# A change to a kernel

A Trainium2 kernel in raw Bass. Each change is traced through the code before it is run; then its result is given, and at the end why.

## The inputs

From the reference program:

~~~python
kernel_name = 'mk_decoder_preln_d2_seqx_r4_7cac3d'
~~~

The reference program's inputs, by name, type and shape:

~~~text
x: float32 [2, 1024, 256]
ctx_1024: float32 [2, 77, 256]
fside_BxSxS2_0: float32 [2, 1024, 77]
L0_attn_in_proj_w: float32 [1024, 256]
L0_attn_conv_w: float32 [512, 1, 4]
L0_attn_conv_b: float32 [512]
L0_attn_x_proj_w: float32 [48, 512]
L0_attn_dt_proj_w: float32 [512, 16]
L0_attn_dt_proj_b: float32 [512]
L0_attn_A_log: float32 [512, 16]
L0_attn_D: float32 [512]
L0_attn_out_proj_w: float32 [256, 512]
L0_xattn_Wq: float32 [256, 256]
L0_xattn_bq: float32 [256]
L0_xattn_Wk: float32 [256, 256]
L0_xattn_bk: float32 [256]
L0_xattn_Wv: float32 [256, 256]
L0_xattn_bv: float32 [256]
L0_xattn_Wo: float32 [256, 256]
L0_xattn_bo: float32 [256]
L0_xattn_distance_scaling: float32 []
L0_ffn_wg: float32 [256, 8]
L0_ffn_w1: float32 [8, 256, 1024]
L0_ffn_w2: float32 [8, 1024, 256]
L1_attn_ln1_g: float32 [256]
L1_attn_ln1_b: float32 [256]
L1_attn_ln2_g: float32 [256]
L1_attn_ln2_b: float32 [256]
L1_attn_ln3_g: float32 [256]
L1_attn_ln3_b: float32 [256]
L1_attn_w_pot: float32 [256, 2]
L1_attn_b_pot: float32 [2]
L1_attn_w_bk: float32 [2, 256]
L1_attn_b_bk: float32 [256]
L1_attn_w_qkv: float32 [256, 1536]
L1_attn_b_qkv: float32 [1536]
L1_attn_w_out: float32 [512, 256]
L1_attn_b_out: float32 [256]
L1_attn_w_ff1: float32 [256, 1024]
L1_attn_b_ff1: float32 [1024]
L1_attn_w_ff2: float32 [1024, 256]
L1_attn_b_ff2: float32 [256]
L1_xattn_Wq: float32 [256, 256]
L1_xattn_bq: float32 [256]
L1_xattn_Wk: float32 [256, 256]
L1_xattn_bk: float32 [256]
L1_xattn_Wv: float32 [256, 256]
L1_xattn_bv: float32 [256]
L1_xattn_Wo: float32 [256, 256]
L1_xattn_bo: float32 [256]
L1_ffn_gate_w: float32 [8, 256]
L1_ffn_w1: float32 [8, 1024, 256]
L1_ffn_w2: float32 [8, 256, 1024]
L1_ffn_w3: float32 [8, 1024, 256]
~~~

## The kernel

This version passes the check below. Parts that the changes do not touch are left out, as marked.

~~~python
from contextlib import ExitStack
import concourse.bass as bass
from concourse import mybir
from concourse.bass import ds
ALU = mybir.AluOpType
ACT = mybir.ActivationFunctionType
F32 = mybir.dt.float32
BF16 = mybir.dt.bfloat16
F32R = mybir.dt.float32r
U32 = mybir.dt.uint32
AX_X = mybir.AxisListType.X
P = 128
B, S, D = 2, 1024, 256
T = B * S
NT = T // P
TB = S // P
KD = D // P
# ... lines 18 to 20 left out
        self.eng, self.sem, self.n, self.base, self.k = eng, sem, 0, None, 0
# ... lines 22 to 35 left out
    def enter(self, i, per):
        self.base, self.k, self.per = i * per + self.n, 0, per
    def leave(self, trips):
        assert self.k == self.per, (self.k, self.per)
        self.base, self.n = None, self.n + trips * self.per
class LayerNorm:
    def __init__(self, g, ctx, name, src, dst, dstT, banks, gain=None, bias=None, split=None, stats=None, arrived=None):
        nc = g.nc
        self.g, self.src, self.dst, self.dstT, self.banks = g, src, dst, dstT, banks
        self.gain, self.bias, self.split = gain, bias, split
        sem = g.semaphores(name + "_")
        self.chain, self.var_ready, self.std_ready = sem("chain"), sem("var_ready"), sem("std_ready")
        self.xn_ready, self.tp_ready, self.xt_ready = sem("xn_ready"), sem("tp_ready"), sem("xt_ready")
# ... lines 49 to 51 left out
        sb = lambda n, s: ctx.enter_context(nc.sbuf_tensor(f"{name}_{n}", s, F32))
        self.arrived = arrived
        self.given = stats is not None
        self.stats = stats if self.given else sb("stats", [P, NT, 6])
# ... lines 56 to 59 left out
        ch = Chain(dve, self.chain)
# ... lines 61 to 99 left out
        bank = self.banks[t % len(self.banks)]
# ... lines 101 to 118 left out
        bank = self.banks[t % len(self.banks)]
# ... lines 120 to 129 left out
        self.x_stats = None
# ... lines 131 to 135 left out
    def keep_stats(self, dve, stats, rows, updated, t):
        if t:
            dve.wait_ge(updated, t)
            dve.bn_stats(stats[:, t - 1, :], rows[:, t - 1, :])
# ... lines 140 to 148 left out
    sb = lambda n, s, dt=F32: ctx.enter_context(nc.sbuf_tensor(n, s, dt))
    g.X = sb("X", [P, NT, D])
    g.XTr = same_place(nc, "XTr", [P, KD, T], F32R)
    g.XT = sb("XT", [P, KD, T])
    g.ident = sb("ident", [P, P])
    g.upper = sb("upper", [P, P])
    g.ones = sb("ones", [P, P])
    g.stats = sb("x_stats", [P, NT, 6])
    g.eps = sb("eps", [P, 2])
    g.ps = ctx.enter_context(nc.psum_tensor("ps", [P, 8, 512], F32))
    g.PS = [g.ps[:, i, :] for i in range(8)]
# ... lines 160 to 178 left out
DI, NS, DC, R = 512, 16, 4, 16
# ... lines 180 to 183 left out
TC = W // P
NU = NS * CI
UR, HR, YR, AR, CR = 2, 8, 8, 6, 2
# ... lines 187 to 191 left out
def mamba(g, a):
    nc = g.nc
    PS = g.PS
    with ExitStack() as ctx:
        sb = lambda n, s, dt=F32: ctx.enter_context(nc.sbuf_tensor(n, s, dt))
        sem = g.semaphores("m_")
# ... lines 198 to 206 left out
        XN = sb("m_XN", [P, TC, D])
# ... lines 208 to 215 left out
        BT = sb("BT", [P, 2, TC, NS])
        ZT = sb("ZT", [P, TC, DI])
        GD = sb("GD", [P, TC, CI, P])
        CB = sb("CB", [P, CR, 4, W])
# ... lines 220 to 223 left out
        HL = sb("HL", [P, NS, CI])
# ... lines 225 to 228 left out
        rstd_ready, xn_ready = sem("rstd_ready"), sem("xn_ready")
# ... lines 230 to 247 left out
        with nc.Block() as block:
# ... lines 249 to 443 left out
                def keep_rows(k):
                    act.wait_ge(xp_full, k + 1)
                    if k == 0:
                        act.wait_ge(ones_ready, 1)
                    if k:
                        act.wait_ge(c_saved, 16 * k)
                    act.activation(XP[0:2 * NS + R, :], PS[6][0:2 * NS + R, :], ACT.Copy).then_inc(xp_ready, 1)
# ... lines 451 to 673 left out
            def _(pool):
                ch, sums = Chain(pool, edge_step), Chain(pool, sum_step)
# ... lines 676 to 728 left out
NH, HD, SK = 16, 16, 77
HALF = NH // 2
HW = HALF * SK
# ... lines 732 to 740 stand in the diff
    with ExitStack() as ctx:
        sb = lambda n, s, dt=F32: ctx.enter_context(nc.sbuf_tensor(pre + n, s, dt))
        sem = g.semaphores(pre)
        wq, wk, wv, wo = (sb(n, [P, KD, D]) for n in ("wq", "wk", "wv", "wo"))
        bq, bk = sb("bq", [P, KD]), sb("bk", [P, KD])
        bv, bo = sb("bv", [P, D]), sb("bo", [P, D])
# ... lines 747 to 753 stand in the diff
        PN = sb("PN", [P, 2, NH, SK])
        PT = sb("PT", [P, 2, 2, NCH, P])
        OT = sb("OT", [P, 2, D])
        zeros = sb("zeros", [P, NCH * P])
        if sparse:
            SC = sb("SC", [P, NT, NH, SK])
            Z8 = sb("Z8", [P, NT * NH, 8])
            reset = sb("reset", [P, NT * NH, 8])
            W8, CS = (QT[:, k, :].rearrange("p (r e) -> p r e", e=8) for k in range(2))
            T8 = g.XT[:, 0, :].rearrange("p (r e) -> p r e", e=8)
            rank = sb("rank", [P, 8])
# ... lines 765 to 770 stand in the diff
        else:
            LB = sb("LB", [P, NT, SK])
            scaling = sb("scaling", [P, 2])
            SC = sb("SC", [P, 2, NH, SK])
            mx, sm, rs = sb("mx", [P, 2, NH]), sb("sm", [P, 2, NH]), sb("rs", [P, 2, NH])
# ... lines 776 to 782 stand in the diff
        v_ready, vs_ready, v_stored, vbd_ready = sem("v_ready"), sem("vs_ready"), sem("v_stored"), sem("vbd_ready")
# ... lines 784 to 799 stand in the diff
            return ps[:, bank0:bank0 + 4, 0:HW // 2]
# ... lines 801 to 811 stand in the diff
                        sp.dma_start(VD[b, h].rearrange("(q w) -> q w", w=NCH * P), zeros[:, :]).then_inc(vz, 16)
                sp.wait_ge(vz, 16 * 2 * B)
                sp.wait_ge(vs_ready, B)
                step = SK * P + HD
                for b in range(B):
                    for h in range(2):
                        dst = VD[b, h, 0:HALF * step].rearrange("(h x) -> h x", x=step)[:, 0:SK * P]
                        dst = dst.rearrange("h (s c) -> s h c", c=P)[:, :, 0:HD]
                        sp.dma_start(dst, VS[0:SK, b, h * P:(h + 1) * P].rearrange("s (h d) -> s h d", d=HD)).then_inc(v_stored, 16)
                sp.wait_ge(v_stored, 16 * 2 * B)
# ... lines 822 to 825 left out
            def _(pool):
                pool.memset(zeros[:, :], 0.0).then_inc(hm, 1)
                pool.memset(hmask[:, :], 1.0).then_inc(hm, 1)
                pool.wait_ge(hm, 2)
                pool.affine_select(out=hmask[:, :], in_=hmask[:, :], compare_op=ALU.is_ge, fill=0.0,
                                   base=0, pattern=[[-HD, HALF]], channel_multiplier=1).then_inc(hm, 1)
                pool.wait_ge(hm, 3)
                pool.affine_select(out=hmask[:, :], in_=hmask[:, :], compare_op=ALU.is_ge, fill=0.0,
                                   base=HD - 1, pattern=[[HD, HALF]], channel_multiplier=-1).then_inc(hm, 1)
                if sparse:
                    pool.memset(reset[:, :, :], 1.0).then_inc(hm, 1)
                    pool.iota(rank[:, :], pattern=[[1, 8]], base=1, channel_multiplier=0,
# ... lines 838 to 869 stand in the diff
                    pe.wait_ge(ln.xt_ready, 4 * (j + 1))
                    for f in range(KD):
# ... lines 872 to 874 left out
                        for kd in range(KD):
                            ins = pe.matmul(PS[4 + k % 2][:, :], wq[:, kd, f * P:(f + 1) * P], g.XT[:, kd, j * 512:(j + 1) * 512],
# ... lines 877 to 931 stand in the diff
                        pe.wait_ge(kbd_ready, 2 * B)
                        pe.wait_ge(vs_ready, B)
                        pe.wait_ge(ln.xt_ready, NT)
                        pe.wait_ge(q_used, KD)
# ... lines 936 to 944 stand in the diff
                        if score_bank(i) == score_bank(i - 1):
# ... lines 946 to 986 stand in the diff
                    act.wait_ge(sc_ready, i + 1)
                    act.activation(SC[:, i, :, :].rearrange("p (q h) s -> p q (h s)", q=4), score_view(score_bank(i)),
                                   ACT.Copy).then_inc(sc_copied, 1)
                for j in range(T // 512):
                    for f in range(KD):
                        act.wait_ge(q_ready, KD * j + f + 1)
                        act.activation(QT[:, f, j * 512:(j + 1) * 512], PS[4 + (KD * j + f) % 2][:, :], ACT.Identity,
                                       bias=bq[:, f:f + 1], scale=HD ** -0.5).then_inc(q_used, 1)
                    if sparse:
                        copy_scores(j)
# ... lines 997 to 1045 stand in the diff
                        dve.wait_ge(sc_copied, i + 1)
# ... lines 1047 to 1057 stand in the diff
                        ch.add(dve.tensor_tensor(t8, w8, rank[:, :].unsqueeze(1).to_broadcast([P, n, 8]), ALU.mult))
                        ch.sync()
                        ch(dve.scalar_tensor_tensor(flat(t8), flat(t8), 1.0, flat(cs), ALU.add, ALU.subtract))
                        ch(dve.tensor_scalar(flat(t8), flat(t8), 0.0, None, ALU.is_gt))
                        ch.add(dve.tensor_reduce(cnt[:, R], t8, AX_X, ALU.add))
                        ch.add(dve.tensor_tensor(w8, w8, t8, ALU.mult))
                        ch.sync()
                        ch.add(dve.tensor_reduce(th[:, R], w8, AX_X, ALU.add))
                        ch.add(dve.reciprocal(rcnt[:, R], cnt[:, R]))
                        ch.add(dve.memset(top[:, :], 0.0))
                        ch.sync()
# ... lines 1069 to 1082 stand in the diff
                                    dve.drain()
                                    dve.tensor_scalar(nt_g, nt_d, 0.0, None, ALU.is_gt)
                                    dve.tensor_scalar(nt_d, nt_d, 0.0, None, ALU.max)
                                    dve.drain()
                                    dve.tensor_reduce(nt_c[:, :], nt_g, AX_X, ALU.add)
                                    dve.tensor_reduce(nt_f[:, :], nt_d, AX_X, ALU.add)
                                    dve.drain()
                                    dve.reciprocal(nt_c[:, :], nt_c[:, :])
                                    dve.drain()
                                    dve.scalar_tensor_tensor(nt_f[:, :], nt_f[:, :], -1.0, nt_c[:, :], ALU.add, ALU.mult)
# ... lines 1093 to 1165 stand in the diff
    attention(g, a, "a1_", True)
E = 8
F = 1024
FC = F // P
CAP = T // E
CB = CAP // P
NTE = NT * E
BIG = float(1 << 20)
class Router:
# ... lines 1175 to 1177 left out
        sb = lambda n, s, dt=F32: ctx.enter_context(nc.sbuf_tensor(pre + "r_" + n, s, dt))
        sem = g.semaphores(pre + "r_")
        self.sb = sb
        self.wg = sb("wg", [P, KD, E])
        self.L, self.EX, self.A1, self.A2 = (sb(n, [P, NT, E]) for n in ("L", "EX", "A1", "A2"))
        self.TOT, self.CUM, self.first = (sb(n, [P, E, NT]) for n in ("TOT", "CUM", "first"))
# ... lines 1184 to 1211 left out
    def row(self, x):
# ... lines 1213 to 1228 left out
def ffn0(g, a):
    nc, PS = g.nc, g.PS
    with ExitStack() as ctx:
        sb = lambda n, s, dt=F32: ctx.enter_context(nc.sbuf_tensor("f0_" + n, s, dt))
        sem = g.semaphores("f0_")
        WR = 2
        w1, w2 = sb("w1", [P, WR, KD, F]), sb("w2", [P, WR, FC, D])
        XN = sb("XN", [P, NT, D])
        rt = Router(g, ctx, "f0_")
        gate, low, loc, slot, keep, gk, t1 = (sb(n, [P, NT]) for n in ("gate", "low", "loc", "slot", "keep", "gk", "t1"))
        NB, HALF = E * CB, FC // 2
# ... lines 1240 to 1246 left out
        kept = g.XT[:, :, :].rearrange("p k n -> p (k n)").rearrange("p (b d) -> p b d", d=D)
# ... lines 1248 to 1253 left out
        ln = LayerNorm(g, ctx, "f0_ln", g.X, XN, g.XT, PS[0:4], stats=g.x_stats)
# ... lines 1255 to 1527 left out
    g.x_stats = g.stats
MB = 2 * T // P + E - 1
KEPT = 16
def ffn1(g, a):
    nc, PS = g.nc, g.PS
    I32 = mybir.dt.int32
    with ExitStack() as ctx:
        sb = lambda n, s, dt=F32: ctx.enter_context(nc.sbuf_tensor("f1_" + n, s, dt))
        sem = g.semaphores("f1_")
        WSZ = 2 * KD * F + FC * D
# ... lines 1538 to 1540 left out
        XN = sb("XN", [P, NT, D])
# ... lines 1542 to 1557 left out
        DI = sb("DI", [P, 4, D])
        kept = g.XT[:, :, :].rearrange("p k n -> p (k n)").rearrange("p (b d) -> p b d", d=D)
# ... lines 1560 to 1570 left out
        ln = LayerNorm(g, ctx, "f1_ln", g.X, XN, g.XT, PS[0:4], stats=g.x_stats)
# ... lines 1572 to 1652 left out
                def load(p):
                    if p < 3 * E:
                        pool.dma_start(stage[:, p % 3, :], a[WPARTS[p % 3]][p // 3]).then_inc(w_loaded[p % 3], 16)
# ... lines 1656 to 1804 left out
                def rows(k):
                    act.wait_ge(dtp_ready, k + 1)
                    act.activation(DIT[:, 0, k % 2, :, :], PS[6][:, 0:D].rearrange("p (k n) -> p k n", k=KD), ACT.Copy).then_inc(dit_ready, 1)
# ... lines 1808 to 1969 left out
        g.x_stats = g.stats
class MixerWeights:
    def __init__(self, g, ctx):
        sb = lambda n, s, dt=F32: ctx.enter_context(g.nc.sbuf_tensor("mix_" + n, s, dt))
# ... lines 1974 to 1979 left out
        room = self.QK[:, :, :, :].rearrange("p s f n -> p (s f n)")
# ... lines 1981 to 1994 left out
    for dst, name in names:
        src = a[name]
# ... lines 1997 to 2005 left out
            self.sp = sb("sp", [P, 5, CL + NT])
# ... lines 2007 to 2020 left out
def mixer_core(g, a, Hrow, XN, x, POT, w, halves):
    nc, PS, ps = g.nc, g.PS, g.ps
    NP = PAIRS
    NQ = 2 * PAIRS * P
    with ExitStack() as ctx:
        sb = lambda n, s, dt=F32: ctx.enter_context(nc.sbuf_tensor("h_" + n, s, dt))
        sem = g.semaphores("h_")
# ... lines 2028 to 2051 left out
        CH, Dn, DD, nDi, sp, CT, tm, mx, rc = x.CH, x.Dn, x.DD, x.nDi, x.sp, x.CT, x.tm, x.mx, x.rc
# ... lines 2053 to 2055 left out
        loaded, w_loaded, late_loaded = sem("loaded"), sem("w_loaded"), sem("late_loaded")
        chain, act_chain, pool_chain = sem("chain"), sem("act_chain"), sem("pool_chain")
        var0_ready, std0_ready, var1_ready, std1_ready = sem("var0_ready"), sem("std0_ready"), sem("var1_ready"), sem("std1_ready")
        xn_ready, tp_ready, xt_ready = sem("xn_ready"), sem("tp_ready"), sem("xt_ready")
# ... lines 2060 to 2065 left out
        ones_ready, mm_ready, q_loaded, ia_ready, a0_loaded, aa_ready, b2_loaded, gg_ready, gr_loaded = (
            sem(n) for n in ("ones_ready", "mm_ready", "q_loaded", "ia_ready", "a0_loaded", "aa_ready", "b2_loaded", "gg_ready", "gr_loaded"))
        lc_ready, lb_ready, lc_copied, eb_ready, lag_ready, ks_in, dm_out, dm_ready = (
            sem(n) for n in ("lc_ready", "lb_ready", "lc_copied", "eb_ready", "lag_ready", "ks_in", "dm_out", "dm_ready"))
# ... lines 2070 to 2073 left out
        bo_added, ws_clear = sem("bo_added"), sem("ws_clear")
        qk_ready, qk_used, v_ready, vv_ready = (sem(n) for n in ("qk_ready", "qk_used", "v_ready", "vv_ready"))
        kt_ready, ks_ready, s_ready, pt_ready, qs_ready = (sem(n) for n in ("kt_ready", "ks_ready", "s_ready", "pt_ready", "qs_ready"))
        o_ready, hb_ready, kv_ready, ws_ready, y_ready, y_used, hbl_ready = (
            sem(n) for n in ("o_ready", "hb_ready", "kv_ready", "ws_ready", "y_ready", "y_used", "hbl_ready"))
# ... lines 2079 to 2083 left out
        ALL, W_ALL, U_ALL = 16 * len(names), 16 * len(w.first()), 16 * len(w.second())
# ... lines 2085 to 2266 left out
                def project(t):
                    pe.wait_ge(hbl_ready, t + 1)
                    pe.wait_ge(ks_ready, min(t + 2, NT))
                    if t == NT - 1:
                        pe.wait_ge(y_used, t)
                    for q in range(NP):
                        ins = products(pe, PS[3][:, 0:D], HB[:, 0, t % 2, q, :], HB[:, 1, t % 2, q, :], h_out[:, q, :], l_out[:, q, :],
                                       q == 0, q == NP - 1)
                    ins.then_inc(y_ready, 1)
                def scores(t):
                    r, tt = (t // GT) % 2, t % GT
                    pe.wait_ge(qk_used, 8 * (t // GT + 1))
                    if t >= 1:
                        pe.wait_ge(pt_ready, t)
                    else:
                        pe.wait_ge(f_used, NT)
                    for h in range(2 * NP):
                        q, lo_ = h // 2, HDW * (h % 2)
                        ins = pe.matmul(PS[4 + h % 2][:, q * P:(q + 1) * P], QK[lo_:lo_ + HDW, r, NP + q, tt * P:(tt + 1) * P],
                                        QK[lo_:lo_ + HDW, r, q, tt * P:(tt + 1) * P], start=True, stop=True)
                    ins.then_inc(s_ready, 1)
# ... lines 2288 to 2673 left out
                def add_out(t):
                    dve.wait_ge(bo_added, t + 1)
                    dve.wait_ge(y_ready, t + 1)
                    dve.tensor_tensor(Hrow[:, t, :], Hrow[:, t, :], PS[3][:, 0:D], ALU.add).then_inc(y_used, 1)
                    dve.wait_ge(y_used, t + 1)
                    dve.bn_stats(h_stats[:, t, :], Hrow[:, t, :]).then_inc(stats_ready, 1)
                    dve.wait_ge(stats_ready, t + 1)
                    dve.bn_aggr(mv3[:, t, :], h_stats[:, t, :]).then_inc(var_ready, 1)
# ... lines 2682 to 2707 left out
def gelu_ffn(g, a, Hrow, w, halves):
    nc, PS = g.nc, g.PS
    with ExitStack() as ctx:
        sb = lambda n, s, dt=F32: ctx.enter_context(nc.sbuf_tensor("g_" + n, s, dt))
        sem = g.semaphores("g_")
        bf1, bf2, h1, l1, h2, l2 = w.bf1, w.bf2, w.h1, w.l1, w.h2, w.l2
        hi, lo = halves
        GN = 256
# ... lines 2716 to 2718 left out
        sums = sem("sums")
# ... lines 2720 to 2802 left out
def lay_out(i):
    import numpy as np
    c = np.ascontiguousarray
    def rows(w):
        return c(w.reshape(-1, P, w.shape[1]).transpose(1, 0, 2))
    def cols(v):
        return c(v.reshape(-1, P).T)
    xp = i["L0_attn_x_proj_w"]
    bc = xp[R:]
    d = {
# ... lines 2813 to 2819 left out
        "m_skip": cols(i["L0_attn_D"]),
        "m_A_log": rows(i["L0_attn_A_log"]),
    }
    ctxT = i["ctx_1024"].reshape(B * SK, KD, P).transpose(2, 1, 0)
# ... lines 2824 to 2834 stand in the diff
    d["f0_wg"] = rows(i["L0_ffn_wg"])
    d["f0_w1"], d["f0_w2"] = experts(i["L0_ffn_w1"]), experts(i["L0_ffn_w2"])
    d["f1_wg"] = rows(i["L1_ffn_gate_w"].T)
# ... lines 2838 to 2840 left out
    lay = "L1_attn_"
# ... lines 2842 to 2846 left out
    bq = i[lay + "b_qkv"]
# ... lines 2848 to 2856 left out
def kernel(**inputs):
# ... lines 2858 to 2864 left out
    rows = r.results[0]["out_rows"]
    return np.ascontiguousarray(rows.transpose(1, 0, 2)).reshape(B, S, D)
~~~

## The check

Each version is built for the chip and then run in the instruction-level simulator with its race detector on. The run must end, and the outputs must be finite and agree with the reference within bounds. A version can fail by a data race, a semaphore race, a deadlock, NaN or inf, wrong values, a read of memory that it has not written, or a refusal by the build. The simulator fills memory that was never written with NaN and refuses most reads of bytes that still belong to an earlier tile.

## Change 1, to the kernel above

~~~diff
--- before.py
+++ after.py
@@ -732,9 +732,9 @@
 NCH = -(-HW // P)
 LASTW = HW - (NCH - 1) * P
 NEWTON = 24
-LATE = 3
-TURN = NT // 2 - 2
-OUT = 384
+FIRST = 9
+PW = 2 * SK
+G4 = 4
 def attention(g, a, pre, sparse):
     nc = g.nc
     ps, PS = g.ps, g.PS
@@ -747,7 +747,8 @@
         ctxT = sb("ctxT", [P, KD, B * SK])
         KT = sb("KT", [P, KD, B * SK])
         hmask = sb("hmask", [P, HALF])
-        KBD = sb("KBD", [P, 2, B, HALF, SK])
+        pmask = sb("pmask", [P, 2])
+        KBD = sb("KBD", [P, KD, B, 2, SK])
         VS = sb("VS", [P, B, D])
         VBD = sb("VBD", [P, B, 2, NCH, P])
         QT = sb("QT", [P, KD, T])
@@ -765,6 +766,7 @@
             cnt, rcnt, th = sb("cnt", [P, NT * NH]), sb("rcnt", [P, NT * NH]), sb("th", [P, NT * NH])
             top = sb("top", [P, 2])
             topw, topi = sb("topw", [1, 1]), sb("topi", [1, 1], mybir.dt.int32)
+            told = sb("told", [1, 1])
             nt_d, nt_g = (g.XT[:, k, 0:NH * SK].rearrange("p (h s) -> p h s", h=NH) for k in (1, 0))
             nt_f, nt_c = sb("nt_f", [P, NH]), sb("nt_c", [P, NH])
             XN = SC[:, 0:4, :, :].rearrange("p a h s -> p (a h s)")[:, 0:NT * D].rearrange("p (t d) -> p t d", d=D)
@@ -776,7 +778,9 @@
             xn_room = sb("xn", [P, NT, D])
             XN = xn_room[:, :, :]
         VD = nc.dram_tensor(pre + "values", (B, 2, NCH * P * P), F32).ap()
-        loaded, hm, vz = sem("loaded"), sem("hm"), sem("vz")
+        k_loaded, q_loaded, v_loaded, o_loaded, b_loaded = (
+            sem("k_loaded"), sem("q_loaded"), sem("v_loaded"), sem("o_loaded"), sem("b_loaded"))
+        hm, vz, mask_ready = sem("hm"), sem("vz"), sem("mask_ready")
         ln = LayerNorm(g, ctx, pre + "ln", g.X, XN, g.XT, PS[0:4], stats=g.x_stats)
         bo_added = sem("bo_added")
         k_ready, kt_ready, kbd_ready = sem("k_ready"), sem("kt_ready"), sem("kbd_ready")
@@ -784,16 +788,16 @@
         q_ready, q_used, bq_scaled = sem("q_ready"), sem("q_used"), sem("bq_scaled")
         sc_ready, sc_used, sc_copied = sem("sc_ready"), sem("sc_used"), sem("sc_copied")
         chain, act_chain = sem("chain"), sem("act_chain")
-        sub_ready, e_ready, rs_ready, pn_ready = sem("sub_ready"), sem("e_ready"), sem("rs_ready"), sem("pn_ready")
-        tpa_ready, pta_ready, ot_ready, otc_ready, o_ready, x_ready = (
-            sem("tpa_ready"), sem("pta_ready"), sem("ot_ready"), sem("otc_ready"), sem("o_ready"), sem("x_ready"))
-        top_ready, topt_ready, lb_ready = sem("top_ready"), sem("topt_ready"), sem("lb_ready")
-        names = [(wq[:, :, :], pre + "wq"), (wk[:, :, :], pre + "wk"), (wv[:, :, :], pre + "wv"), (wo[:, :, :], pre + "wo"),
-                 (bq[:, :], pre + "bq"), (bk[:, :], pre + "bk"), (ctxT[:, :, :], "ctxT"),
-                 (bv[:, :], pre + "bv"), (bo[:, :], pre + "bo")]
-        if not sparse:
-            names += [(LB[:, :, :], "dist"), (scaling[:, 0:1], "scaling")]
-        ALL = 16 * len(names)
+        mx_ready, sub_ready, e_ready, rs_ready, pn_ready = (
+            sem("mx_ready"), sem("sub_ready"), sem("e_ready"), sem("rs_ready"), sem("pn_ready"))
+        tpa_ready, pta_ready, ot_ready, otc_ready, o_ready = (
+            sem("tpa_ready"), sem("pta_ready"), sem("ot_ready"), sem("otc_ready"), sem("o_ready"))
+        x_kept, x_ready = sem("x_kept"), sem("x_ready")
+        top_ready, topt_ready, th_ready, lb_ready = sem("top_ready"), sem("topt_ready"), sem("th_ready"), sem("lb_ready")
+        kept = FIRST if sparse else NT
+        groups = ((0, FIRST), (FIRST, NT))
+        def room(i):
+            return 0 if sparse and i % 2 else 4
         def score_bank(i):
             return 4 * (i % 2) if sparse and i >= T // 512 else 0
         def score_view(bank0):
@@ -801,11 +805,23 @@
         with nc.Block() as block:
             @block.sync
             def _(sp):
-                for dst, name in names:
+                def load(dst, name, landed):
                     src = a[name]
                     if dst.shape[0] == P and src.shape[0] == 1:
                         src = src.to_broadcast([P, src.shape[1]])
-                    sp.dma_start(dst, src).then_inc(loaded, 16)
+                    sp.dma_start(dst, src).then_inc(landed, 16)
+                load(wk[:, :, :], pre + "wk", k_loaded)
+                load(ctxT[:, :, :], "ctxT", k_loaded)
+                load(bk[:, :], pre + "bk", k_loaded)
+                load(wv[:, :, :], pre + "wv", v_loaded)
+                load(wq[:, :, :], pre + "wq", q_loaded)
+                load(bq[:, :], pre + "bq", q_loaded)
+                load(bv[:, :], pre + "bv", v_loaded)
+                if not sparse:
+                    load(scaling[:, 0:1], "scaling", b_loaded)
+                    load(LB[:, :, :], "dist", b_loaded)
+                load(wo[:, :, :], pre + "wo", o_loaded)
+                load(bo[:, :], pre + "bo", o_loaded)
                 sp.wait_ge(hm, 1)
                 for b in range(B):
                     for h in range(2):
@@ -838,32 +854,50 @@
                               allow_small_or_imprecise_dtypes=True).then_inc(hm, 1)
                     pool.wait_ge(hm, 6)
                     pool.memset(reset[:, :, 0:1], 0.0).then_inc(hm, 1)
-                pool.wait_ge(loaded, ALL)
-                with pool.Fori(0, NT) as i:
-                    pool.wait_ge(ln.xn_ready, i + 1)
-                    row = g.X[:, ds(i, 1), :].rearrange("p a d -> p (a d)")
-                    pool.tensor_tensor(row, row, bo[:, :], ALU.add).then_inc(bo_added, 1)
-                if not sparse:
-                    with pool.Fori(0, NT // 2) as j:
-                        for u in range(2):
-                            pool.wait_ge(rs_ready, 2 * j + u + 1)
-                            pool.tensor_tensor(PN[:, u, :, :], PN[:, u, :, :],
-                                               rs[:, u, :].unsqueeze(2).to_broadcast([P, NH, SK]),
-                                               ALU.mult).then_inc(pn_ready, 1)
+                pool.wait_ge(o_loaded, 32)
+                pool.wait_ge(ln.xn_ready, NT)
+                for j in range(4):
+                    rows = g.X[:, 4 * j:4 * j + 4, :]
+                    pool.tensor_tensor(rows, rows, bo[:, :].unsqueeze(1).to_broadcast([P, 4, D]), ALU.add).then_inc(bo_added, 1)
+                def subtract(n):
+                    pool.wait_ge(mx_ready, n + 1)
+                    pool.tensor_tensor(SC[:, n % 2, :, :], SC[:, n % 2, :, :],
+                                       mx[:, n % 2, :].unsqueeze(2).to_broadcast([P, NH, SK]), ALU.subtract).then_inc(sub_ready, 1)
+                def scale(n):
+                    pool.wait_ge(rs_ready, n + 1)
+                    pool.tensor_tensor(PN[:, n % 2, :, :], PN[:, n % 2, :, :],
+                                       rs[:, n % 2, :].unsqueeze(2).to_broadcast([P, NH, SK]), ALU.mult).then_inc(pn_ready, 1)
+                if sparse:
+                    for k, (first, last) in enumerate(groups):
+                        pool.wait_ge(th_ready, k + 1)
+                        for i in range(first, last):
+                            if i >= 2:
+                                pool.wait_ge(tpa_ready, 3 * (i - 1))
+                            pool.tensor_tensor(PN[:, i % 2, :, :], SC[:, i, :, :],
+                                               th[:, i * NH:(i + 1) * NH].unsqueeze(2).to_broadcast([P, NH, SK]),
+                                               ALU.subtract).then_inc(pn_ready, 1)
+                else:
+                    for n in range(NT + 1):
+                        if n < NT:
+                            subtract(n)
+                        if n >= 1:
+                            scale(n - 1)
             @block.tensor
             def _(pe):
-                pe.wait_ge(loaded, ALL)
+                pe.wait_ge(k_loaded, 48)
                 for k in range(KD):
                     for kd in range(KD):
                         ins = pe.matmul(PS[4 + k][:, 0:B * SK], wk[:, kd, k * P:(k + 1) * P], ctxT[:, kd, :],
                                         start=(kd == 0), stop=(kd == KD - 1))
                     ins.then_inc(k_ready, 1)
+                pe.wait_ge(v_loaded, 32)
                 for b in range(B):
                     for kd in range(KD):
                         ins = pe.matmul(PS[6 + b][0:SK, 0:D], ctxT[:, kd, b * SK:(b + 1) * SK], wv[:, kd, :],
                                         start=(kd == 0), stop=(kd == KD - 1))
                     ins.then_inc(v_ready, 1)
                 ln.pe(pe)
+                pe.wait_ge(q_loaded, 32)
                 def queries(j):
                     if j == 0:
                         pe.wait_ge(kt_ready, KD)
@@ -877,55 +911,60 @@
                                             start=(kd == 0), stop=(kd == KD - 1))
                         ins.then_inc(q_ready, 1)
                 def scores(i):
-                    for q in range(4):
-                        half, hh = q // 2, q % 2
-                        ins = pe.matmul(PS[q + score_bank(i)][:, 0:HW // 2], QT[:, half, i * P:(i + 1) * P],
-                                        KBD[:, half, i // TB, 4 * hh:4 * hh + 4, :].rearrange("p h s -> p (h s)"),
-                                        start=True, stop=True)
-                    return ins
-                def project(i):
-                    pe.wait_ge(otc_ready, i + 1)
-                    for c in range(2):
-                        for h in range(2):
-                            ins = pe.matmul(PS[2 + c][:, OUT:OUT + P], OT[:, i % 2, h * P:(h + 1) * P], wo[:, h, c * P:(c + 1) * P],
-                                            start=(h == 0), stop=(h == 1))
-                    return ins
-                def round_(n):
-                    if n >= 1:
-                        pe.wait_ge(sc_used, n)
-                    if n < NT:
-                        ins = scores(n)
-                    if n >= 4:
-                        ins = project(n - 4)
+                    bank0 = score_bank(i)
+                    for k in range(KD):
+                        for r in range(G4):
+                            e = slice(32 * r, 32 * r + 32)
+                            ins = pe.matmul(PS[bank0 + r][:, k * PW:(k + 1) * PW], QT[e, k, i * P:(i + 1) * P],
+                                            KBD[e, k, i // TB, :, :].rearrange("p h s -> p (h s)"), start=True, stop=True)
                     ins.then_inc(sc_ready, 1)
                 def transpose_weights(i):
                     pe.wait_ge(pn_ready, i + 1)
                     weights = PN[:, i % 2, :, :].rearrange("p h s -> p (h s)")
+                    before = i - 2 if sparse else i - 1
                     for h in range(2):
-                        if i >= 1:
-                            pe.wait_ge(pta_ready, 3 * (i - 1) + h + 1)
+                        if before >= 0:
+                            pe.wait_ge(pta_ready, 3 * before + h + 1)
                         for m in range(NCH - 1):
-                            ins = pe.transpose(PS[4 + h][:, m * P:(m + 1) * P], weights[:, h * HW + m * P:h * HW + (m + 1) * P],
+                            ins = pe.transpose(PS[room(i) + h][:, m * P:(m + 1) * P], weights[:, h * HW + m * P:h * HW + (m + 1) * P],
                                                g.ident[:, :])
                         ins.then_inc(tpa_ready, 1)
-                    if i >= 1:
-                        pe.wait_ge(pta_ready, 3 * i)
+                    if before >= 0:
+                        pe.wait_ge(pta_ready, 3 * before + 3)
                     for h in range(2):
-                        ins = pe.transpose(PS[6][0:LASTW, h * P:(h + 1) * P], weights[:, (h + 1) * HW - LASTW:(h + 1) * HW],
+                        ins = pe.transpose(PS[room(i) + 2][0:LASTW, h * P:(h + 1) * P], weights[:, (h + 1) * HW - LASTW:(h + 1) * HW],
                                            g.ident[:, :])
                     ins.then_inc(tpa_ready, 1)
                 def weigh_values(i):
                     if i == 0:
                         pe.wait_ge(vbd_ready, 16 * 2 * B)
-                    if i >= 1:
-                        pe.wait_ge(otc_ready, i)
+                    before = i - 2 if sparse else i - 1
+                    if before >= kept:
+                        pe.wait_ge(x_ready, before - kept + 1)
+                    elif before >= 0:
+                        pe.wait_ge(x_kept, before + 1)
                     pe.wait_ge(pta_ready, 3 * (i + 1))
                     for h in range(2):
-                        for m in range(NCH):
-                            w = P if m < NCH - 1 else LASTW
-                            ins = pe.matmul(PS[7][:, h * P:(h + 1) * P], VBD[0:w, i // TB, h, m, :], PT[0:w, i % 2, h, m, :],
-                                            start=(m == 0), stop=(m == NCH - 1))
+                        for step in range(2):
+                            for r in range(G4):
+                                m = r + step
+                                w = P if m < NCH - 1 else LASTW
+                                c = slice(32 * r, 32 * r + 32)
+                                ins = pe.matmul(PS[room(i) + 3][c, h * P:(h + 1) * P], VBD[0:w, i // TB, h, m, c],
+                                                PT[0:w, i % 2, h, m, :], start=(step == 0), stop=(step == 1))
                     ins.then_inc(ot_ready, 1)
+                def project(i):
+                    out = PS[room(i) + 3][:, D:2 * D]
+                    if i == 0:
+                        pe.wait_ge(o_loaded, 32)
+                        pe.wait_ge(bo_added, 4)
+                    pe.wait_ge(otc_ready, i + 1)
+                    if i < kept:
+                        pe.matmul(out, g.ident[:, :], g.X[:, i, :], start=True, stop=False)
+                    for h in range(2):
+                        ins = pe.matmul(out, OT[:, i % 2, h * P:(h + 1) * P], wo[:, h, :],
+                                        start=(h == 0 and i >= kept), stop=(h == 1))
+                    ins.then_inc(o_ready, 1)
                 for j in range(T // 512):
                     queries(j)
                     if j == 0:
@@ -936,9 +975,11 @@
                     if sparse:
                         if j >= 1:
                             pe.wait_ge(sc_copied, j)
-                        scores(j).then_inc(sc_ready, 1)
-                    elif j < 2:
-                        round_(j)
+                        scores(j)
+                    elif j < 3:
+                        if j >= 1:
+                            pe.wait_ge(sc_used, j)
+                        scores(j)
                 pe.wait_ge(q_used, KD * (T // 512))
                 if sparse:
                     for i in range(T // 512, NT):
@@ -946,41 +987,46 @@
                             pe.wait_ge(sc_copied, i)
                         else:
                             pe.wait_ge(sc_copied, i - 1)
-                        scores(i).then_inc(sc_ready, 1)
+                        scores(i)
                     pe.wait_ge(sc_copied, NT)
-                def turn_top(half):
-                    pe.wait_ge(top_ready, half + 1)
-                    pe.transpose(PS[0][0:2, 0:P], top[:, :], g.ident[:, :]).then_inc(topt_ready, 1)
-                for i in range(NT + 2):
-                    if sparse and i == 0:
-                        turn_top(0)
-                    if not sparse:
-                        round_(i + 2)
-                    elif i >= 2:
-                        if i >= 3:
-                            pe.wait_ge(x_ready, i - 2)
-                        project(i - 2).then_inc(o_ready, 1)
-                        if i == TURN:
-                            turn_top(1)
-                    if 1 <= i <= NT:
-                        weigh_values(i - 1)
-                    if i < NT:
-                        transpose_weights(i)
+                    for k, (first, last) in enumerate(groups):
+                        pe.wait_ge(top_ready, k + 1)
+                        pe.transpose(PS[0][0:2, 0:P], top[:, :], g.ident[:, :]).then_inc(topt_ready, 1)
+                        for n in range(first, last + 2):
+                            if n < last:
+                                transpose_weights(n)
+                            if first <= n - 1 < last:
+                                weigh_values(n - 1)
+                            if first <= n - 2 < last:
+                                project(n - 2)
+                else:
+                    for n in range(2, NT + 3):
+                        if n >= 3:
+                            weigh_values(n - 3)
+                        if n + 1 < NT:
+                            pe.wait_ge(sc_used, n + 1)
+                            scores(n + 1)
+                        if n >= 3:
+                            project(n - 3)
+                        if n - 2 < NT:
+                            transpose_weights(n - 2)
             @block.scalar
             def _(act):
                 ln.act_std(act)
-                act.wait_ge(loaded, ALL)
                 ch = Chain(act, act_chain)
+                act.wait_ge(k_loaded, 48)
+                for k in range(KD):
+                    act.wait_ge(k_ready, k + 1)
+                    act.activation(KT[:, k, :], PS[4 + k][:, 0:B * SK], ACT.Identity, bias=bk[:, k:k + 1]).then_inc(kt_ready, 1)
+                act.wait_ge(q_loaded, 32)
+                act.activation(bq[:, :], bq[:, :], ACT.Copy, scale=HD ** -0.5).then_inc(bq_scaled, 1)
                 if not sparse:
+                    act.wait_ge(b_loaded, 32)
                     ch.add(act.activation(LB[:, :, :], LB[:, :, :], ACT.Ln, bias=g.eps[:, 1:2]))
                     ch.add(act.activation(scaling[:, 1:2], scaling[:, 0:1], ACT.Abs))
                     ch.sync()
                     ch(act.mul(scaling[:, 1:2], scaling[:, 1:2], -1.0))
                     act.activation(LB[:, :, :], LB[:, :, :], ACT.Copy, scale=scaling[:, 1:2]).then_inc(lb_ready, 1)
-                act.activation(bq[:, :], bq[:, :], ACT.Copy, scale=HD ** -0.5).then_inc(bq_scaled, 1)
-                for k in range(KD):
-                    act.wait_ge(k_ready, k + 1)
-                    act.activation(KT[:, k, :], PS[4 + k][:, 0:B * SK], ACT.Identity, bias=bk[:, k:k + 1]).then_inc(kt_ready, 1)
                 ln.act_transposed(act)
                 act.wait_ge(bq_scaled, 1)
                 def copy_scores(i):
@@ -997,49 +1043,60 @@
                 if sparse:
                     for i in range(T // 512, NT):
                         copy_scores(i)
-                def out_steps(i, u):
+                def turned(i):
                     fn = ACT.Relu if sparse else ACT.Copy
                     for h in range(2):
                         act.wait_ge(tpa_ready, 3 * i + h + 1)
-                        act.activation(PT[:, u, h, 0:NCH - 1, :], PS[4 + h][:, :].rearrange("p (m n) -> p m n", n=P),
+                        act.activation(PT[:, i % 2, h, 0:NCH - 1, :], PS[room(i) + h][:, :].rearrange("p (m n) -> p m n", n=P),
                                        fn).then_inc(pta_ready, 1)
                     act.wait_ge(tpa_ready, 3 * i + 3)
-                    act.activation(PT[0:LASTW, u, :, NCH - 1, :], PS[6][0:LASTW, 0:2 * P].rearrange("p (h n) -> p h n", h=2),
-                                   fn).then_inc(pta_ready, 1)
-                def exponentials(i, u):
+                    act.activation(PT[0:LASTW, i % 2, :, NCH - 1, :],
+                                   PS[room(i) + 2][0:LASTW, 0:2 * P].rearrange("p (h n) -> p h n", h=2), fn).then_inc(pta_ready, 1)
+                def exponentials(i):
                     act.wait_ge(sub_ready, i + 1)
-                    act.activation(PN[:, u, :, :], SC[:, u, :, :], ACT.Exp).then_inc(e_ready, 1)
-                def outputs(i, u):
+                    act.activation(PN[:, i % 2, :, :], SC[:, i % 2, :, :], ACT.Exp).then_inc(e_ready, 1)
+                def outputs(i):
+                    if i >= 2:
+                        act.wait_ge(o_ready, i - 1)
                     act.wait_ge(ot_ready, i + 1)
-                    act.activation(OT[:, u, :], PS[7][:, 0:D], ACT.Copy).then_inc(otc_ready, 1)
-                if not sparse:
-                    exponentials(0, 0)
-                    exponentials(1, 1)
-                out_steps(0, 0)
-                with act.Fori(0, NT // 2 - 1) as j:
-                    for u in range(2):
-                        i = 2 * j + u
-                        if not sparse:
-                            exponentials(i + 2, u)
-                        outputs(i, u)
-                        out_steps(i + 1, 1 - u)
-                outputs(NT - 2, 0)
-                out_steps(NT - 1, 1)
-                outputs(NT - 1, 1)
+                    act.activation(OT[:, i % 2, :], PS[room(i) + 3][:, 0:D], ACT.Copy).then_inc(otc_ready, 1)
+                def keep_rows(i):
+                    act.wait_ge(o_ready, i + 1)
+                    act.activation(g.X[:, i, :], PS[room(i) + 3][:, D:2 * D], ACT.Copy).then_inc(x_kept, 1)
+                if sparse:
+                    for first, last in groups:
+                        for n in range(first, last + 2):
+                            if n < last:
+                                turned(n)
+                            if first <= n - 1 < last:
+                                outputs(n - 1)
+                            if first <= n - 2 < min(last, kept):
+                                keep_rows(n - 2)
+                else:
+                    for n in range(1, NT + 3):
+                        if n <= NT:
+                            exponentials(n - 1)
+                        if n >= 3:
+                            outputs(n - 3)
+                            keep_rows(n - 3)
+                        if 0 <= n - 2 < NT:
+                            turned(n - 2)
             @block.vector
             def _(dve):
                 ch = Chain(dve, chain)
                 ln.dve(dve)
-                dve.wait_ge(loaded, ALL)
                 dve.wait_ge(hm, 4)
+                dve.tensor_reduce(pmask[:, :], hmask[:, :].rearrange("p (g e) -> p e g", e=2), AX_X, ALU.add).then_inc(mask_ready, 1)
+                dve.wait_ge(v_loaded, 32)
                 for b in range(B):
                     dve.wait_ge(v_ready, b + 1)
                     dve.tensor_tensor(VS[0:SK, b, :], PS[6 + b][0:SK, 0:D], bv[0:SK, :], ALU.add).then_inc(vs_ready, 1)
-                for h in range(2):
+                dve.wait_ge(mask_ready, 1)
+                for h in range(KD):
                     for b in range(B):
                         dve.wait_ge(kt_ready, h + 1)
-                        dve.tensor_tensor(KBD[:, h, b, :, :], KT[:, h, b * SK:(b + 1) * SK].unsqueeze(1).to_broadcast([P, HALF, SK]),
-                                          hmask[:, :].unsqueeze(2).to_broadcast([P, HALF, SK]), ALU.mult).then_inc(kbd_ready, 1)
+                        dve.tensor_tensor(KBD[:, h, b, :, :], KT[:, h, b * SK:(b + 1) * SK].unsqueeze(1).to_broadcast([P, 2, SK]),
+                                          pmask[:, :].unsqueeze(2).to_broadcast([P, 2, SK]), ALU.mult).then_inc(kbd_ready, 1)
                 if sparse:
                     flat = lambda x: x.rearrange("p r e -> p (r e)")
                     def largest(i):
@@ -1047,11 +1104,12 @@
                         for h in range(NH):
                             ins = dve.max(Z8[:, i * NH + h, :], SC[:, i, h, :])
                         ins.then_inc(sc_used, 1)
-                    def thresholds(half):
-                        n = NT * NH // 2
-                        R = slice(half * n, (half + 1) * n)
+                    def thresholds(k):
+                        first, last = groups[k]
+                        n = (last - first) * NH
+                        R = slice(first * NH, last * NH)
                         z8, w8, cs, t8 = Z8[:, R, :], W8[:, R, :], CS[:, R, :], T8[:, R, :]
-                        dve.wait_ge(sc_used, NT // 2 * (half + 1))
+                        dve.wait_ge(sc_used, last)
                         dve.wait_ge(hm, 7)
                         ch(dve.tensor_tensor(w8, z8, z8[:, :, 0:1].to_broadcast([P, n, 8]), ALU.subtract))
                         ch.add(dve.tensor_tensor_scan(flat(cs), flat(reset[:, R, :]), flat(w8), 0.0, ALU.mult, ALU.add))
@@ -1069,14 +1127,15 @@
                         dve.tensor_reduce(top[:, 0:1], cnt[:, R], AX_X, ALU.max).then_inc(top_ready, 1)
                         ch(dve.scalar_tensor_tensor(th[:, R], th[:, R], -1.0, rcnt[:, R], ALU.add, ALU.mult))
                         ch(dve.tensor_tensor(th[:, R], th[:, R], z8[:, :, 0], ALU.add))
-                    def wide_supports(half):
-                        dve.wait_ge(topt_ready, half + 1)
+                    def wide_supports(k):
+                        first, last = groups[k]
+                        dve.wait_ge(topt_ready, k + 1)
                         ch(dve.tensor_reduce(topw[0:1, :], PS[0][0:1, 0:P], AX_X, ALU.max))
                         ch(dve.tensor_copy(topi[0:1, 0:1], topw[0:1, :]))
                         widest = dve.value_load(topi[0:1, 0:1], min_val=0, max_val=8)
                         with dve.If(widest >= 8):
                             with dve.Fori(0, NEWTON) as it:
-                                with dve.Fori(half * NT // 2, (half + 1) * NT // 2) as i:
+                                with dve.Fori(first, last) as i:
                                     thv = th[:, ds(i * NH, NH)]
                                     dve.tensor_tensor(nt_d, SC[:, ds(i, 1), :, :].rearrange("p a h s -> p (a h) s"),
                                                       thv.unsqueeze(2).to_broadcast([P, NH, SK]), ALU.subtract)
@@ -1093,73 +1152,49 @@
                                     dve.drain()
                                     dve.tensor_tensor(thv, thv, nt_f[:, :], ALU.add)
                                     dve.drain()
-                    for i in range(NT // 2):
+                        dve.memset(told[0:1, :], 0.0).then_inc(th_ready, 1)
+                    for i in range(FIRST):
                         largest(i)
                     thresholds(0)
-                    for i in range(NT // 2, NT - LATE):
+                    largest(FIRST)
+                    wide_supports(0)
+                    for i in range(FIRST + 1, NT):
                         largest(i)
-                    wide_supports(0)
-                def add_out(i):
-                    row = g.X[:, ds(i, 1), :].rearrange("p a (c n) -> p (a c) n", n=P)
-                    return dve.tensor_tensor(row, row, ps[:, 2:4, OUT:OUT + P], ALU.add)
-                dve.wait_ge(bo_added, NT)
-                if sparse:
-                    def weights(i):
-                        dve.tensor_tensor(PN[:, i % 2, :, :], SC[:, i, :, :],
-                                          th[:, i * NH:(i + 1) * NH].unsqueeze(2).to_broadcast([P, NH, SK]), ALU.subtract).then_inc(pn_ready, 1)
-                    weights(0)
-                    weights(1)
-                    for i in range(NT):
-                        if i == TURN:
-                            wide_supports(1)
-                        if i + 2 < NT:
-                            dve.wait_ge(tpa_ready, 3 * i + 3)
-                            weights(i + 2)
-                        if i < LATE:
-                            largest(NT - LATE + i)
-                        if i == LATE:
-                            thresholds(1)
+                    thresholds(1)
+                    wide_supports(1)
+                    for i in range(FIRST):
+                        dve.wait_ge(x_kept, i + 1)
+                        dve.bn_stats(g.stats[:, i, :], g.X[:, i, :])
+                    for i in range(FIRST, NT):
                         dve.wait_ge(o_ready, i + 1)
-                        add_out(i).then_inc(x_ready, 1)
-                        g.keep_stats(dve, g.stats, g.X, x_ready, i)
-                    g.keep_stats(dve, g.stats, g.X, x_ready, NT)
+                        dve.tensor_tensor(g.X[:, i, :], g.X[:, i, :], PS[room(i) + 3][:, D:2 * D], ALU.add).then_inc(x_ready, 1)
+                        dve.wait_ge(x_ready, i - FIRST + 1)
+                        dve.bn_stats(g.stats[:, i, :], g.X[:, i, :])
                 else:
                     dve.wait_ge(lb_ready, 1)
-                    def round_(n, u, scores=True, output=True):
+                    def biased(n):
+                        u = n % 2
                         dve.wait_ge(sc_ready, n + 1)
-                        if scores:
-                            for q in range(4):
-                                ins = dve.tensor_tensor(SC[:, u, 4 * q:4 * q + 4, :], PS[q][:, 0:HW // 2].rearrange("p (h s) -> p h s", s=SK),
-                                                        LB[:, ds(n, 1), :].to_broadcast([P, 4, SK]), ALU.add)
-                        if output:
-                            ins = add_out(n - 4)
+                        for q in range(4):
+                            ins = dve.tensor_tensor(SC[:, u, 4 * q:4 * q + 4, :], PS[q][:, 0:HW // 2].rearrange("p (h s) -> p h s", s=SK),
+                                                    LB[:, n, :].unsqueeze(1).to_broadcast([P, 4, SK]), ALU.add)
                         ins.then_inc(sc_used, 1)
-                        if scores:
-                            dve.wait_ge(sc_used, n + 1)
-                            ch(dve.tensor_reduce(mx[:, u, :], SC[:, u, :, :], AX_X, ALU.max))
-                            dve.tensor_tensor(SC[:, u, :, :], SC[:, u, :, :], mx[:, u, :].unsqueeze(2).to_broadcast([P, NH, SK]),
-                                              ALU.subtract).then_inc(sub_ready, 1)
-                    def sums(i, u):
+                        dve.wait_ge(sc_used, n + 1)
+                        dve.tensor_reduce(mx[:, u, :], SC[:, u, :, :], AX_X, ALU.max).then_inc(mx_ready, 1)
+                    def sums(i):
+                        u = i % 2
                         dve.wait_ge(e_ready, i + 1)
                         ch(dve.tensor_reduce(sm[:, u, :], PN[:, u, :, :], AX_X, ALU.add))
                         dve.reciprocal(rs[:, u, :], sm[:, u, :]).then_inc(rs_ready, 1)
-                    round_(0, 0, output=False)
-                    round_(1, 1, output=False)
-                    for i in range(2):
-                        sums(i, i)
-                        round_(i + 2, i, output=False)
-                    with dve.Fori(0, NT // 2 - 2) as j:
-                        ch.enter(j, 4)
-                        for u in range(2):
-                            sums(2 * j + u + 2, u)
-                            round_(2 * j + u + 4, u)
-                    ch.leave(NT // 2 - 2)
-                    for i in range(2):
-                        sums(NT - 2 + i, i)
-                        round_(NT + i, i, scores=False)
-                    round_(NT + 2, 0, scores=False)
-                    round_(NT + 3, 1, scores=False)
-    g.x_stats = g.stats if sparse else None
+                    for n in range(NT + 1):
+                        if n < NT:
+                            biased(n)
+                        if n >= 1:
+                            sums(n - 1)
+                    for i in range(NT):
+                        dve.wait_ge(x_kept, i + 1)
+                        dve.bn_stats(g.stats[:, i, :], g.X[:, i, :])
+    g.x_stats = g.stats
 def xattn0(g, a):
     attention(g, a, "a0_", False)
 def xattn1(g, a):
@@ -2824,11 +2859,13 @@
     d["ctxT"] = c(ctxT)
     d["dist"] = c(i["fside_BxSxS2_0"].reshape(NT, P, SK).transpose(1, 0, 2))
     d["scaling"] = c(i["L0_xattn_distance_scaling"].reshape(1, 1))
+    by_pairs = np.arange(D).reshape(G4, 2, 2, HD).transpose(1, 0, 2, 3).reshape(-1)
     for pre, lay, t in (("a0_", "L0_xattn_", True), ("a1_", "L1_xattn_", False)):
         for n in "qkvo":
             w = i[lay + "W" + n]
-            d[pre + "w" + n] = rows(w.T if t else w)
-        d[pre + "bq"], d[pre + "bk"] = cols(i[lay + "bq"]), cols(i[lay + "bk"])
+            w = w.T if t else w
+            d[pre + "w" + n] = rows(w[:, by_pairs] if n in "qk" else w)
+        d[pre + "bq"], d[pre + "bk"] = cols(i[lay + "bq"][by_pairs]), cols(i[lay + "bk"][by_pairs])
         d[pre + "bv"], d[pre + "bo"] = c(i[lay + "bv"][None]), c(i[lay + "bo"][None])
     def experts(w):
         return c(w.reshape(E, -1, P, w.shape[2]).transpose(0, 2, 1, 3))
~~~

### Trace

1. Hunks in order.
- Constants: `LATE`, `TURN`, `OUT` go; `FIRST = 9`, `PW = 154`, `G4 = 4` come.
- SBUF: `pmask` [P,2], `told`; `KBD` shrinks to [P,2,2,2,77].
- Semaphores: `loaded` splits into `k_/q_/v_/o_/b_loaded`; new `mask_ready`, `mx_ready`, `x_kept`, `th_ready`; `kept`, `groups`, `room(i)`.
- SP: loads reordered, one semaphore per group.
- Pool: `bo` added in four blocks; pool takes over `subtract` and the sparse weights.
- PE: `scores` in row tiles of 32, `weigh_values` in column tiles, `project` into `PS[room+3][:, D:2D]` with an identity matmul of X; new loops.
- ACT: unrolled loops, `keep_rows` writes `g.X`.
- DVE: `pmask`, pair-masked `KBD`, groups (0,9) and (9,16), `bn_stats` for both variants.
- Host: `by_pairs` permutes the columns of wq, wk, bq, bk.

2. Load semaphores, counted from the SP lines.
- `k_loaded`: wk, ctxT, bk, total 48; PE and ACT wait for 48.
- `q_loaded`: wq, bq, total 32; waits for 32.
- `b_loaded`: scaling, LB, total 32; wait for 32.
- `o_loaded`: wo, bo, total 32; waits for 32.
- `v_loaded`: `load(wv[:, :, :], pre + "wv", v_loaded)` and `load(bv[:, :], pre + "bv", v_loaded)`. Two DMAs, total 32. `pe.wait_ge(v_loaded, 32)` and `dve.wait_ge(v_loaded, 32)` ask for the full sum.

Can any wait pass on a partial count? The Trainium skill, "DMA: Bandwidth & Descriptors", warns that a shared semaphore can be filled early by another DMA; here each threshold equals the sum of all increments, so it cannot. ctxT, read by the value matmuls, is covered by PE's earlier wait for 48.

3. Head layout. `by_pairs` at new position (k, g, e, d) holds old column g·64 + k·32 + e·16 + d, so head 4g + 2k + e. `scores` writes bank r, columns k·154 + e·77, so bank q holds head 4q + 2k + e at slot 2k + e. This matches `SC[:, u, 4q:4q+4]`. `pmask[p, e]` sums `hmask[p, 2g+e]`, which is 1 when (p//16) % 2 == e. Correct. Row tiles go to four different banks, k = 0 and 1 of one bank share a row tile, and both are single matmuls with `start=True`, so clearing bits loses no data.

4. `weigh_values` chunks. HW = 616, NCH = 5, LASTW = 104. Output partitions 32r..32r+31 are heads 2r, 2r+1, whose rows are 154r..154r+153. Chunks r and r+1 cover 128r..128r+255. r=0: 0..153 inside 0..255. r=3: 462..615 inside 384..615. r=2: 308..461 inside 256..511. All fit. Each column tile has its own quadrant; step 0 starts and step 1 accumulates before h=1 clears the bits. `project` for i < kept starts with the identity matmul, then accumulates; for i >= kept `h == 0` starts. The accumulation flags are sound.

5. Dense schedule, bank 7 (`room` = 4). PE order at n=3: weigh(0), scores(4), project(0), transpose(1). `project(0)` waits `otc_ready >= 1`, after ACT's read of columns 0:256. `weigh_values(1)` waits `x_kept >= 1`, after `keep_rows(0)`. Bank 7 passes between the engines strictly in turn. Banks 4 to 6: `transpose_weights(i)` waits `pta_ready` 3(i-1)+h+1; the first follows `pe.wait_ge(q_used, 8)`. PT slot i%2 is rewritten after `tpa_ready` of tile i, a PE completion later than weigh(i-2).

6. Dense schedule, SC, mx, PN, rs.
- `biased(n)` overwrites SC[n%2]. DVE order: biased0, biased1, sums0, biased2. `sums(0)` waits `e_ready >= 1`, so exp(0) and subtract(0) are complete. Closed for SC and mx.
- `exponentials(i)` overwrites PN[i%2], last read by transpose(i-2). ACT at n = i+1 runs exp(i); iteration n = i ran `turned(i-2)`, which waits `tpa_ready >= 3(i-2)+3`. Closed. `scale(i-2)` precedes that transpose through `pn_ready`, which also guards rs.
- Deadlock? ACT n=3: exp(2) needs sub(2), mx(2), scores(2), which PE issues at j=2 after `sc_used >= 2`. During the queries ACT is in its q loop and needs DVE only through PE, for `kbd_ready`, `vs_ready` and `sc_used` up to 2, all raised before `sums(0)`. PE n=2 waits `sc_used >= 3`: biased(2) follows sums(0), which needs exp(0), ACT n=1. Pool order sub0, sub1, scale0, sub2. transpose(0) needs scale(0), available. ACT n=2: exp(1), turned(0). PE n=4 waits `sc_used >= 5`: biased(4) follows sums(2), exp(2) at ACT n=3. The last trips (n=17, 18) issue only weigh and project of 14, 15. No cycle.

7. `bo` added to X. Pool waits `ln.xn_ready >= NT`; the removed loop waited i+1 up to 16, so the count is one per row. `project(0)` waits `bo_added >= 4` before the identity matmul reads X. DVE lost `dve.wait_ge(bo_added, NT)`; its sparse add on rows 9..15 waits `o_ready >= i+1`, which lies behind project(0). Ordered through that chain. `g.stats` is rewritten after `x_kept`, far behind `xn_ready`. The consumer ffn0 receives `stats=g.x_stats`; the stats come from final rows.

8. Sparse schedule, banks. Even tiles use 4..7, odd tiles 0..3. Group 0: PE transposes `top` into PS[0] after `sc_copied >= 16`. DVE reads `PS[0][0:1, 0:P]` in `wide_supports(0)`. `transpose_weights(1)` next writes PS[0]; it waits `pn_ready >= 2`, behind `th_ready >= 1`, behind the DVE read and its chain wait. Group 1: the `top` transpose into PS[0] follows weigh(7), which waited `pta_ready >= 24`, so `turned(7)` has finished. `transpose_weights(9)` waits `pn_ready >= 10`, behind `th_ready >= 2`. Bank room+3: weigh(i) waits `x_kept >= i-1` for before < 9 (weigh(9): 8, weigh(10): 9), then weigh(11) waits `x_ready >= 1`, DVE's add of row 9 from bank 3. weigh(15): `x_ready >= 5`. Matching.

9. Sparse schedule, SBUF.
- `top` is rewritten by the memset in `thresholds(1)`; DVE has waited `topt_ready >= 1` in `wide_supports(0)`. Closed.
- `th` is published by the `told` memset, after a chained add or a `dve.drain()`. Pool reads it after `th_ready`.
- W8 and CS alias QT: `thresholds(0)` waits for `sc_used >= 9` and `hm >= 7`. Does it overwrite QT while scores(9..15) still read it? W8 rows 0..143 are QT[:, 0, 0:1152] and CS the same columns of k=1: tiles 0..8 exactly, as 9·128 = 1152. Later scores read columns from 1152 on. Disjoint. T8 aliases `g.XT[:, 0, 0:1152]`; scores(8) follows all queries and `q_used >= 8`. `nt_d`, `nt_g` likewise come later.
- Pool's PN write waits `tpa_ready >= 3(i-1)`, the end of transpose(i-2).
- OT: `outputs(i)` waits `o_ready >= i-1`.
- DVE group 1: `largest(9)` needs `sc_copied >= 10`, independent of DVE; project(9) needs no DVE add. Rows 0..8 `x_kept` arrive before. No cycle.

10. Operands. Pool's new instructions touch only SBUF. The row tile at partitions 96..127 and the column tile at 96 are positions the Trainium skill, "TensorE: Matmul & The Clock Gate", lists as allowed (0/32/64/96). fp32 throughout; whether the builder restricts fp32 tiling, the Trainium skill does not say. Lines 822 to 825 and the `LayerNorm` body are left out.

11. Weighing. No wait is partial, every slot reuse found its guard, and the head permutation agrees with the readers. The riskiest new accesses are pool's read of `th`, closed by `pool.wait_ge(th_ready, k + 1)` behind DVE's chain, and the shared bank room+3, closed by the `x_kept`/`x_ready` waits in `weigh_values`. A residual risk lies in the build refusing tiles at partition 96 or in the detector's view of same-engine order. The forecast is a pass.

Verdict before the run: it passes the check (chance of passing: 66 in 100).

### Result

The version passed the check. It also gave the right result on a Trainium2 chip.

## Why change 1 passed

A near version failed with a data race:

~~~text
PsumBankConflict: PSUM bank conflict (core 0): Activation READ(ps) and the earlier PE WRITE(ps) both use PSUM bank 7, partitions 0-31, and nothing orders them: the earlier instruction is PE instruction #2571 and engine Activation is only synchronized with PE instructions through #2562.
Prior Instruction I-7487 :  PE Matmult wait:S[a0_bo_added]>=4 out=[dt.float32@ps_set+3840:[[4096, 128], [1, 256]]] in=[dt.float32@X_set:[[4096, 128], [1, 256]], dt.float32@ident_set:[[128, 128], [1, 128]]] start_tensor_calc=True stop_tensor_calc=False tile_size=(128, 128) tile_position=(0, 0) 
[cut]
~~~

From that version to this one:

~~~diff
--- before.py
+++ after.py
@@ -959,7 +959,7 @@
                         pe.wait_ge(o_loaded, 32)
                         pe.wait_ge(bo_added, 4)
+                    pe.wait_ge(otc_ready, i + 1)
                     if i < kept:
                         pe.matmul(out, g.ident[:, :], g.X[:, i, :], start=True, stop=False)
-                    pe.wait_ge(otc_ready, i + 1)
                     for h in range(2):
                         ins = pe.matmul(out, OT[:, i % 2, h * P:(h + 1) * P], wo[:, h, :],
~~~

The tightest place is the bank `PS[room(i) + 3]`, bank 7 in the dense variant. `weigh_values(i)` writes columns `0:D`, ACT's `outputs(i)` reads `PS[room(i) + 3][:, 0:D]`, and `project(i)` writes `[:, D:2 * D]` of the same bank. The columns are disjoint, but the Trainium skill, "PSUM — Partial Sum Buffer", states that two engines on one bank and quadrant collide even at different addresses, with an error status and possibly wrong reads. The guard must go by bank.

`pe.wait_ge(otc_ready, i + 1)` stands ahead of every matmul of `project`, including `pe.matmul(out, g.ident[:, :], g.X[:, i, :], start=True, stop=False)`, although that matmul does not read `OT`.

The near version issued the identity matmul before this wait. The message names it: I-7487 carries `wait:S[a0_bo_added]>=4`, so i = 0, reads X and ident, and writes `ps_set+3840` = 7·512 + 256, bank 7 from column 256. The message is cut before the ACT instruction, but the code identifies it: ACT reads bank 7 in `outputs` and in `keep_rows`, and `keep_rows(0)` waits for `o_ready`, behind all of `project(0)`. The read is `outputs(0)`, which waits only for `ot_ready >= 1` from `weigh_values(0)`; ACT is synchronized through #2562, short of #2571, a gap that fits the eight matmuls of `scores(4)` in between. With the wait first, the read completes before the write, and `keep_rows(i)` follows it through `o_ready`.

The trace in hindsight. The forecast was right. Step 5 decided it: "`project(0)` waits `otc_ready >= 1`, after ACT's read of columns 0:256", with step 8 covering the sparse banks. One sentence of step 6 is false: trip n=17 issues not only weigh and project of 14 but also `transpose_weights(15)`, since `n - 2 < NT` still holds; only n=18 is weigh and project alone. The absence of a cycle is unaffected. The closing step named the shared bank but credited only the `x_kept`/`x_ready` waits; the near run shows that the position of the `otc_ready` wait matters too. Steps 5 and 9 used the printed `pe.wait_ge(q_used, KD * (T // 512))`, a threshold of 8; step 7 inferred the `xn_ready` count from the removed loop, since the `LayerNorm` body is left out. The build and the chip run settle the doubts of steps 10 and 11 on fp32 tiles at partition 96.

To carry over. When a change places two results in different columns of one PSUM bank, check that the wait for the other engine's read comes before the first matmul into that bank, even a seeding matmul that needs none of the data read.
